# A change to a kernel

A Trainium2 kernel in raw Bass. Each change is traced through the code before it is run; then its result is given, and at the end why.

## The inputs

From the reference program:

~~~python
kernel_name = 'mk_adaln_d1_jaxref_r8_85358e'
_drawn_inputs = setup_inputs
def setup_inputs(seed: int=0):
    np.random.seed(seed)
    _w = jnp.asarray
    def _L0_attn_setup():
        import jax, jax.numpy as jnp
        import numpy as np
        B, T, D = (4, 256, 128)
        key = jax.random.key(seed)
        kx, kq, kk, kv = jax.random.split(key, 4)
        scale = 1.0 / np.sqrt(D)
        return {'x': jax.random.normal(kx, (B, T, D), dtype=jnp.float32), 'Wq': jax.random.normal(kq, (D, D), dtype=jnp.float32) * scale, 'Wk': jax.random.normal(kk, (D, D), dtype=jnp.float32) * scale, 'Wv': jax.random.normal(kv, (D, D), dtype=jnp.float32) * scale}
    _L0_attn_in = _L0_attn_setup()
    def _L0_ffn_setup():
        import jax, jax.numpy as jnp
        import numpy as np
        D = 128
        H = 256
        E = 8
        TOP_K = 2
        N_SHARED = 1
        B, S = (2, 128)
        key = jax.random.key(seed)
        ks = jax.random.split(key, 12)
        sc = 0.02
        return {'hidden': jax.random.normal(ks[0], (B, S, D), jnp.float32), 'router_w': jax.random.normal(ks[1], (D, E), jnp.float32) * sc, 'router_b': jnp.zeros((E,), jnp.float32), 'sw1': jax.random.normal(ks[2], (D, H), jnp.float32) * sc, 'sb1': jnp.zeros((H,), jnp.float32), 'sw2': jax.random.normal(ks[3], (H, D), jnp.float32) * sc, 'sb2': jnp.zeros((D,), jnp.float32), 'rw1': jax.random.normal(ks[4], (E, D, H), jnp.float32) * sc, 'rb1': jnp.zeros((E, H), jnp.float32), 'rw2': jax.random.normal(ks[5], (E, H, D), jnp.float32) * sc, 'rb2': jnp.zeros((E, D), jnp.float32)}
    _L0_ffn_in = _L0_ffn_setup()
    _L0_c = _w((lambda *s: np.random.randn(*s).astype(np.float32) * 0.05)(4, 128))
    _L0_wmod = _w((lambda *s: np.random.randn(*s).astype(np.float32) * 0.05)(128, 6 * 128) * 128 ** (-0.5))
    _d = {'L0_attn_x': _L0_attn_in['x'], 'L0_attn_Wq': _L0_attn_in['Wq'], 'L0_attn_Wk': _L0_attn_in['Wk'], 'L0_attn_Wv': _L0_attn_in['Wv'], 'L0_ffn_router_w': _L0_ffn_in['router_w'], 'L0_ffn_router_b': _L0_ffn_in['router_b'], 'L0_ffn_sw1': _L0_ffn_in['sw1'], 'L0_ffn_sb1': _L0_ffn_in['sb1'], 'L0_ffn_sw2': _L0_ffn_in['sw2'], 'L0_ffn_sb2': _L0_ffn_in['sb2'], 'L0_ffn_rw1': _L0_ffn_in['rw1'], 'L0_ffn_rb1': _L0_ffn_in['rb1'], 'L0_ffn_rw2': _L0_ffn_in['rw2'], 'L0_ffn_rb2': _L0_ffn_in['rb2'], 'L0_c': _L0_c, 'L0_wmod': _L0_wmod}
    _x0 = _d['L0_attn_x']
    _d['L0_attn_x'] = jax.random.normal(jax.random.fold_in(jax.random.key(seed), 1), (4, 512, 128), dtype=_x0.dtype)
    del _x0
    return _d
def setup_inputs(seed=0):
    import zlib
    import numpy as np
    out = dict(_drawn_inputs(seed))
    spreads = {'L0_ffn_router_b': (0.0, 0.8),
     'L0_ffn_sb1': (0.0, 0.8),
     'L0_ffn_sb2': (0.0, 0.287),
     'L0_ffn_rb1': (0.0, 0.8),
     'L0_ffn_rb2': (0.0, 0.8)}
    factors = {'L0_ffn_router_w': 8.0,
     'L0_ffn_sw1': 6.067,
     'L0_ffn_sw2': 5.556,
     'L0_ffn_rw1': 8.0,
     'L0_ffn_rw2': 8.0}
    for name, (base, spread) in spreads.items():
        noise = np.random.default_rng([zlib.crc32(name.encode()), seed]).standard_normal(out[name].shape)
        drawn = base * np.exp(spread * noise) if base else spread * noise
        out[name] = jnp.asarray(drawn.astype(out[name].dtype))
    for name, factor in factors.items():
        out[name] = (out[name] * factor).astype(out[name].dtype)
    return out
~~~

## The kernel

This version passes the check below. Parts that the changes do not touch are left out, as marked.

~~~python
import concourse.bass as bass
from concourse import mybir
from contextlib import ExitStack
import math
F32 = mybir.dt.float32
F32R = mybir.dt.float32r
ALU = mybir.AluOpType
ACT = mybir.ActivationFunctionType
AX = mybir.AxisListType
P = 128
EPS = 1e-5
def adaln_attention_moe(nc, x, early, late, router_b, w1, w2, rb2, out):
    B, S, D = x.shape
    T = S // P
    E = rb2.shape[0]
    NE = E + 1
    HC = w1.shape[2] // P
    NK = NE * HC
    assert D == P and S == 512 and w1.shape[1] == NE
    SCALE = float(D) ** -0.5
    HB = 2
# ... lines 22 to 33 stand in the diff
    H2_LO_LATE = ((B - 2, 19), (B - 1, 35))
# ... lines 35 to 41 stand in the diff
        def sem(name):
            return ctx.enter_context(nc.semaphore(name))
        def full(t):
            return t.bitcast(F32)
        early_sb = sb("early_sb", [P, early.shape[1]])
        late_sb = sb("late_sb", [P, late.shape[1]])
        c_t = early_sb[:, 0:B]
        wmod = early_sb[:, B:B + 6 * D].rearrange("p (m n) -> p m n", m=6)
        o = 0
# ... lines 51 to 57 stand in the diff
        rb2_sb = sb("rb2_sb", [KW, D])
        rb2_hi = sb("rb2_hi", [KW, D], F32R)
        rb2_st = sb("rb2_st", [KW, D], F32R)
        ident = sb("ident", [P, P])
        order = sb("order", [P, E])
        half = sb("half", [P, T])
        euler = sb("euler", [P, T, E])
        w_sb = sb("w_sb", [P, 2 * NE * HC * P])
        w1_sb = w_sb[:, 0:NE * HC * P].rearrange("p (e n) -> p e n", e=NE)
        w2_sb = w_sb[:, NE * HC * P:].rearrange("p (e n) -> p e n", e=NE)
        w1_hi = sb("w1_hi", [P, NE, HC * P], F32R)
# ... lines 69 to 99 left out
        ht = sb("ht", [P, 3, S])
        ht_hi = sb("ht_hi", [P, 2, S], F32R)
        ht_lo = sb("ht_lo", [P, 2, S], F32R)
        q_f = sb("q_f", [P, PLAIN, S])
        q_hi = sb("q_hi", [P, 2, S], F32R)
        q_lo = sb("q_lo", [P, 2, S], F32R)
        nmax = sb("nmax", [P, B, T])
        rsum = sb("rsum", [P, B, T])
        rinv = sb("rinv", [P, B, T])
        n_mid = sb("n_mid", [P, T, D])
        p_sb = sb("p_sb", [P, T, S])
        pt_sb = sb("pt_sb", [P, HB, T, HT * P])
        n2_sb = sb("n2_sb", [P, T, D])
        lg = sb("lg", [P, B, T, E])
        le = sb("le", [P, B, T, E])
        ex = sb("ex", [P, B, T, E])
        es = sb("es", [P, T])[:]
# ... lines 117 to 128 stand in the diff
        SL = 4
        act_sb = p_sb
        t_sb = pt_sb[:].rearrange("p a k q -> p (a k q)").rearrange("p (a s) -> p a s", a=SL)
        t_hi = sb("t_hi", [P, SL, S], F32R)
        t_lo = sb("t_lo", [P, SL, S], F32R)
        out_sb = x_sb[:, 0:2]
        y_sb = x_sb[:, 2:4].rearrange("p b t d -> p b (t d)")
        bank = [ctx.enter_context(nc.psum_tensor(f"bank{i}", [P, 512], F32)) for i in range(8)]
        s_ps, t_ps = bank[0:2], bank[2:4]
        a_ps, q_ps, c_ps, o_ps = bank[4:8]
        x_ps = (c_ps, o_ps)
        hid_ps = bank[0:AHEAD]
        acc_ps = bank[6:8]
        y_last_ps = (a_ps, q_ps)
        def in_q_bank(n, width, count):
# ... lines 144 to 149 stand in the diff
        chosen = (chosen_first, in_q_bank(3, E, T))
        wt = in_q_bank(4, E, T)
        er = in_q_bank(5, T, 1)[:, 0]
        lmax = in_q_bank(6, T, B)
        early_in = sem("early_in")
        x_in = [sem(f"x_in{b}") for b in range(B)]
        late_in = sem("late_in")
        small_in = sem("small_in")
        w1_in = sem("w1_in")
        w2_in = sem("w2_in")
        stored = [sem(f"stored{i}") for i in range(2)]
        stored_last = sem("stored_last")
        consts_ready = sem("consts_ready")
# ... lines 163 to 205 left out
        var_eps2_ready = sem("var_eps2_ready")
        rstd2_ready = sem("rstd2_ready")
        n2_ready = sem("n2_ready")
        n2_transposed = sem("n2_transposed")
        h2_ready = sem("h2_ready")
        h2_hi_ready = sem("h2_hi_ready")
        h2_lo_ready = sem("h2_lo_ready")
        router_mm = sem("router_mm")
        logits_ready = sem("logits_ready")
        route_steps_done = sem("route_steps_done")
        router_exp_ready = sem("router_exp_ready")
# ... lines 217 to 225 stand in the diff
        wb_in = {e: sem(f"wb_in{e}") for e in range(1, NE)}
        weighed_ready = sem("weighed_ready")
        t_hi_ready = sem("t_hi_ready")
        t_lo_ready = sem("t_lo_ready")
        accumulated = sem("accumulated")
        y_ready = sem("y_ready")
        y_transposed = sem("y_transposed")
        out_ready = sem("out_ready")
        SEQ = [(b, k) for b in range(B - 1) for k in range(NK)]
        SEQ += [(B - 1, k) for k in range(HC, NK)] + [(B - 1, k) for k in range(HC)]
        block = ctx.enter_context(nc.Block())
        HALVES = (slice(0, HT * P), slice(HT * P, S))
        def q_pieces(b):
            return tuple(zip((q_ps[:, HALVES[0]], c_ps[:, HALVES[1]]), HALVES)) if b == 0 else ((q_ps[:], slice(0, S)),)
# ... lines 240 to 242 left out
            return b + 1 + (n if b == 0 else 1)
        def weighed(K):
            return sum(k >= HC for b, k in SEQ[:K + 1])
        @block.sync
        def _(sp):
            def load_x(b):
                sp.dma_start(x_sb[:, b], x[b].rearrange("(p t) d -> p t d", t=T)).then_inc(x_in[b], 16)
            load_x(0)
            sp.dma_start(early_sb[:], early).then_inc(early_in, 16)
            sp.dma_start(late_sb[:], late).then_inc(late_in, 16)
            for b in range(1, B):
# ... lines 254 to 266 stand in the diff
                for e in range(1, NE):
                    if b:
# ... lines 269 to 275 stand in the diff
            def store_half(h):
                ts = slice(h * HT, (h + 1) * HT)
                sp.wait_ge(out_ready, B + h)
                sp.dma_start(out[B - 1].rearrange("(p t) d -> p t d", t=T)[:, ts], out_sb[:, (B - 1) % 2, ts]).then_inc(stored_last, 16)
            for b in range(B):
                spread_weights(b)
                if b:
                    store(b - 1)
            for h in range(HB):
                store_half(h)
            for i in range(2):
                sp.wait_ge(stored[i], 16 * ((B - i) // 2))
            sp.wait_ge(stored_last, 16 * HB)
# ... lines 289 to 294 stand in the diff
                i = pool.memset(order[:, e:e + 1], float(E - e))
# ... lines 296 to 302 stand in the diff
                pool.wait_ge(ves, b + 1)
                pool.tensor_tensor(rstd[:, n, b], ve[:, n, b], half[:], ALU.pow).then_inc(rss, 1)
                pool.wait_ge(rss, b + 1)
            def norm1(b):
                rsqrt_var(0, b, var_eps1_ready, rstd1_ready)
                if b < 2:
                    return
                normalise(0, b, x_sb, (), 0, n_sb[:, b], n_ready)
            def normalise(n, b, src, readers, read, dst, done):
                pool.tensor_tensor(n_mid[:], src[:, b], mv[:, n, b, :, 0:1].to_broadcast([P, T, D]), ALU.subtract).then_inc(centred, 1)
                pool.wait_ge(centred, b - 1 if n == 0 else b + B - 1)
                for reader in readers:
                    pool.wait_ge(reader, read)
                pool.tensor_tensor(dst, n_mid[:], rstd[:, n, b, :, None].to_broadcast([P, T, D]), ALU.mult).then_inc(done, 1)
# ... lines 317 to 322 left out
            def h2_split_lo(b):
                pool.wait_ge(h2_hi_ready, b + 1)
                pool.tensor_tensor(h2_lo[:, b], h2[:, b % 2], full(h2_hi[:, b]), ALU.subtract).then_inc(h2_lo_ready, 1)
            def weights_lo(e):
                pool.wait_ge(w_hi_ready, e + 1)
                pool.tensor_tensor(w1_lo[:, e], w1_sb[:, e], full(w1_hi[:, e]), ALU.subtract)
                pool.tensor_tensor(w2_lo[:, e], w2_sb[:, e], full(w2_hi[:, e]), ALU.subtract).then_inc(w_lo_ready, 1)
# ... lines 330 to 333 left out
            pool.tensor_tensor(wv_ga[:], wv[:, None].to_broadcast([P, B, D]), ga[:, :, None].to_broadcast([P, B, D]),
                               ALU.mult).then_inc(wv_ga_ready, 1)
            for u in range(U):
# ... lines 337 to 339 left out
                if u in (U - 4, U - 2):
                    norm2((u - U + 4) // HB)
                if u == U - 3:
# ... lines 343 to 353 left out
        def _(act):
            act.wait_ge(early_in, 16)
            act.activation(silu_e[:], c_t, ACT.Exp, scale=-1.0).then_inc(silu_exp_ready, 1)
            def ht_make(b):
                if b == 0:
                    act.wait_ge(cols1_ready, 1)
                    act.wait_ge(n0_half_transposed, 1)
                    act.activation(ht[:, 0, HALVES[0]], a_ps[:, HALVES[0]], ACT.Identity, scale=ca1[:, 0:1],
# ... lines 362 to 365 left out
                else:
# ... lines 367 to 370 left out
                    act.activation(ht[:, b % 3], a_ps[:], ACT.Identity, scale=ca1[:, b:b + 1], bias=cols[:, SA, b:b + 1]).then_inc(ht_ready, 1)
                if b >= PLAIN:
# ... lines 373 to 377 left out
                    act.activation(ht_hi[:, b % 2], ht[:, b % 3], ACT.Copy).then_inc(ht_hi_ready, 1)
            def q_split_hi(b):
# ... lines 380 to 383 left out
                for n, (ps, cs) in enumerate(q_pieces(b)):
                    act.wait_ge(q_ready, q_count(b, n))
                    act.activation(q_f[:, b, cs] if b < PLAIN else q_hi[:, b % 2, cs], ps, ACT.Copy).then_inc(q_hi_ready, 1)
# ... lines 387 to 393 left out
            def pt_evict(n):
# ... lines 395 to 398 left out
                act.activation(pt_sb[:, u % 2, :, i * P:(i + 1) * P], t_ps[n % 2][:].rearrange("p (k q) -> p k q", k=T),
                               ACT.Copy).then_inc(pt_ready, 1)
            def h2_make(b):
# ... lines 402 to 404 left out
                    act.wait_ge(h2_lo_ready, b - 1)
                    act.wait_ge(router_mm, b - 1)
                act.activation(h2[:, b % 2], a_ps[:], ACT.Identity, scale=cb1[:, b:b + 1], bias=cols[:, SB, b:b + 1]).then_inc(h2_ready, 1)
                act.wait_ge(h2_ready, b + 1)
                act.activation(h2_hi[:, b], h2[:, b % 2], ACT.Copy).then_inc(h2_hi_ready, 1)
            def weights_hi(e):
                if e == 0:
                    act.wait_ge(w1_in, 16)
                    act.wait_ge(w2_in, 16)
                act.activation(w1_hi[:, e], w1_sb[:, e], ACT.Copy)
                act.activation(w2_hi[:, e], w2_sb[:, e], ACT.Copy).then_inc(w_hi_ready, 1)
# ... lines 416 to 426 stand in the diff
                b, first = u // HB, u % HB == 0
                for i in range(HT):
                    if i == 0 and first and 0 < b < B - 1:
                        ht_make(b + 1)
                    if u:
                        pt_evict(HT * (u - 1) + i)
                    if i == 0 and not first and b + 1 < B:
                        q_split_hi(b + 1)
                    if i == 0 and u == U - 2:
                        router_exp(0)
                    if u == 0 and i == 1:
                        ht_make(1)
                    if u < U:
# ... lines 440 to 447 stand in the diff
                    act.wait_ge(wv_ga_transposed, 1)
                    act.activation(wvt_ga[:], o_ps[:].rearrange("p (b d) -> p b d", b=B), ACT.Copy).then_inc(wvt_ga_ready, 1)
                if 2 <= u < U - 1:
                    for e in range(NE * (u - 2) // (U - 3), NE * (u - 1) // (U - 3)):
                        weights_hi(e)
            def gelus(K):
                b, k = SEQ[K]
                act.wait_ge(hidden_ready, K + 1)
                if K >= SL:
                    if SEQ[K - SL][1] < HC:
                        act.wait_ge(t_hi_ready, K - SL + 1)
# ... lines 459 to 462 left out
            def split_hi(K):
# ... lines 464 to 468 left out
                if K >= SL:
                    act.wait_ge(accumulated, K - SL + 1)
                    act.wait_ge(t_lo_ready, K - SL + 1)
                src = act_sb if k < HC else t_sb
                act.activation(t_hi[:, K % SL], src[:, K % SL], ACT.Copy).then_inc(t_hi_ready, 1)
            def y_evac(b, cs=slice(0, S)):
                act.wait_ge(accumulated, (b + 1) * NK)
                if b >= 2:
                    act.wait_ge(y_transposed, b - 1)
                act.activation(y_sb[:, b % 2, cs], acc_ps[b % 2][:, cs], ACT.Identity, scale=gb[:, b:b + 1],
                               bias=gbb2[:, b:b + 1]).then_inc(y_ready, 1)
            for K in range(HC):
                gelus(K)
                split_hi(K)
            gelus(HC)
            for K in range(HC, B * NK):
                b, k = divmod(K, NK)
                if K + 1 < B * NK:
                    gelus(K + 1)
                for late, when in H2_LATE:
# ... lines 489 to 496 stand in the diff
                y_evac(B - 1, slice(h * HT * P, (h + 1) * HT * P))
        @block.vector
        def _(dve):
            def layer_stats(n, b, src, sts, t0, t1):
                for t in range(t0, t1):
                    i = dve.bn_stats(stats[:, n, b, t], src[:, b, t])
                i.then_inc(sts, 1)
            def layer_mean_var(n, b, sts, mvs, ves):
                dve.wait_ge(sts, (b + 1) * (1 if n == 0 else HB))
                for t in range(T):
# ... lines 507 to 509 left out
                dve.tensor_scalar(ve[:, n, b], mv[:, n, b, :, 1], EPS, None, ALU.add).then_inc(ves, 1)
# ... lines 511 to 514 left out
            def norm1(b, t0, t1):
                dve.wait_ge(rstd1_ready, b + 1)
                for t in range(t0, t1):
                    i = dve.tensor_scalar(n_sb[:, b, t], x_sb[:, b, t], mv[:, 0, b, t, 0:1], rstd[:, 0, b, t:t + 1],
                                          ALU.subtract, ALU.mult)
# ... lines 520 to 523 left out
            def ht_split_lo(b):
# ... lines 525 to 527 left out
                dve.tensor_tensor(ht_lo[:, b % 2], ht[:, b % 3], full(ht_hi[:, b % 2]), ALU.subtract).then_inc(ht_lo_ready, 1)
            def q_split_lo(b):
# ... lines 530 to 532 left out
                dve.tensor_tensor(q_lo[:, b % 2], q_ps[:], full(q_hi[:, b % 2]), ALU.subtract).then_inc(q_lo_ready, 1)
            def value_evict(b):
                dve.wait_ge(values_mm, b + 1)
                dve.tensor_copy(v_sb[:, b].rearrange("p t d -> p (t d)"), a_ps[:]).then_inc(values_ready, 1)
# ... lines 537 to 543 left out
            def residual(u):
# ... lines 545 to 547 left out
                for t in range(t0, t0 + HT):
                    i = dve.scalar_tensor_tensor(x1_sb[:, b, t], x_ps[u % 2][:, (t - t0) * D:(t - t0 + 1) * D], rinv[:, b, t:t + 1],
                                                 x_sb[:, b, t], ALU.mult, ALU.add)
# ... lines 551 to 557 left out
            def norm2(b, t):
                if t == 0:
                    dve.wait_ge(rstd2_ready, b + 1)
                    dve.wait_ge(n2_transposed, b)
                i = dve.tensor_scalar(n2_sb[:, t], x1_sb[:, b, t], mv[:, 1, b, t, 0:1], rstd[:, 1, b, t:t + 1], ALU.subtract, ALU.mult)
                if t == T - 1:
                    i.then_inc(n2_ready, 1)
            def h2_split_lo(b):
                dve.wait_ge(h2_hi_ready, b + 1)
                dve.tensor_tensor(h2_lo[:, b], h2[:, b % 2], full(h2_hi[:, b]), ALU.subtract).then_inc(h2_lo_ready, 1)
            def router_logits(b):
# ... lines 569 to 576 stand in the diff
                dve.tensor_tensor(le[:, b], lg[:, b], lmax[:, b, :, None].to_broadcast([P, T, E]), ALU.subtract).then_inc(logits_less_max_ready, 1)
            def router_steps(b):
                count = [ROUTE_STEPS * b]
                def step(make, *args):
                    if count[0]:
                        dve.wait_ge(route_steps_done, count[0])
                    make(*args).then_inc(route_steps_done, 1)
                    count[0] += 1
                def by_token(a):
                    return a[:, :, None].to_broadcast([P, T, E])
                dve.wait_ge(router_exp_ready, b + 1)
                step(dve.tensor_reduce, es, ex[:, b], AX.X, ALU.add)
                yield
                step(dve.reciprocal, er, es)
                yield
                step(dve.tensor_tensor, pr, ex[:, b], by_token(er), ALU.mult)
                yield
                for n, left in enumerate((pr, pr_left)):
                    step(dve.tensor_reduce, top, left, AX.X, ALU.max)
                    yield
                    step(dve.tensor_tensor, is_top, left, by_token(top), ALU.is_ge)
                    yield
                    step(dve.tensor_tensor, is_top, is_top, order[:, None].to_broadcast([P, T, E]), ALU.mult)
                    yield
                    step(dve.tensor_reduce, first_of, is_top, AX.X, ALU.max)
                    yield
                    step(dve.tensor_tensor, chosen[n], is_top, by_token(first_of), ALU.is_equal)
                    yield
                    if n == 0:
                        step(dve.scalar_tensor_tensor, pr_left, chosen[0], -2.0, pr, ALU.mult, ALU.add)
                        yield
                step(dve.tensor_tensor, chosen[0], chosen[0], chosen[1], ALU.add)
                yield
# ... lines 610 to 628 stand in the diff
            dve.wait_ge(silu_steps, 1)
            dve.reciprocal(silu_r[:], silu_d[:]).then_inc(silu_steps, 1)
            dve.wait_ge(silu_steps, 2)
            dve.tensor_tensor(silu_s[:], silu_r[:], c_t, ALU.mult).then_inc(silu_steps, 1)
            norm1(0, 0, HT)
            dve.wait_ge(modulation_mm, 1)
            dve.tensor_copy(cols[:, SA:GA + 1], t_ps[0][:, 0:3 * B].rearrange("p (m b) -> p m b", m=3)).then_inc(cols_ready, 1)
            dve.wait_ge(cols_ready, 1)
            dve.tensor_scalar(ca1[:], cols[:, CA], 1.0, None, ALU.add).then_inc(cols1_ready, 1)
            norm1(0, HT, T)
            dve.wait_ge(g_ready, 1)
            dve.tensor_scalar(g_f[:], q_ps[:, 0:D], SCALE, None, ALU.mult).then_inc(g_split_steps, 1)
            stats1(1)
            def gate_columns(n, m):
                dve.tensor_scalar(g_sign[:, n], cols[:, m], 0.0, 2.0, ALU.is_ge, ALU.mult).then_inc(g_cols_steps, 1)
                dve.wait_ge(g_cols_steps, 4 * n + 1)
                dve.tensor_scalar(g_unit[:, n], g_sign[:, n], -1.0, None, ALU.add).then_inc(g_cols_steps, 1)
# ... lines 646 to 650 left out
            def g_split():
# ... lines 652 to 654 left out
                dve.tensor_tensor(g_lo[:], g_f[:], full(g_hi[:]), ALU.subtract).then_inc(g_split_steps, 1)
            def set_up(u):
# ... lines 657 to 665 left out
                if u == 2:
# ... lines 667 to 669 left out
                    dve.tensor_scalar(cb1[:], cols[:, CB], 1.0, None, ALU.add).then_inc(cols1_ready, 1)
# ... lines 671 to 673 left out
                if u == 3:
# ... lines 675 to 677 left out
                    dve.tensor_copy(rb2_st[0:64], full(rb2_hi[0:64]))
                    dve.tensor_tensor(rb2_st[64:KW], rb2_sb[64:KW], full(rb2_hi[64:KW]), ALU.subtract).then_inc(rb2_steps, 1)
# ... lines 680 to 683 left out
            for u in range(U + 1):
                b, first = u // HB, u % HB == 0
                if u < U:
                    row_max(HT * u)
                    if u == U - 2:
                        route_on(ROUTE_ATTENTION[0])
                    if u == U - 1:
                        route_on(ROUTE_ATTENTION[2])
# ... lines 692 to 713 left out
                if u == U - 2:
                    route_on(ROUTE_ATTENTION[1])
                if u >= 2:
                    residual(u - 2)
                    stats2(u - 2)
                if not first and b + 3 < B:
                    stats1(b + 3)
                if u < U:
                    set_up(u)
                if u == U - 3:
                    router_logits(0)
# ... lines 725 to 731 stand in the diff
                if k < HC:
                    return
                e = k // HC
                dve.wait_ge(gelu_ready, K + 1)
                dve.wait_ge(wb_in[e], 16 * (b + 1))
                if K >= SL:
                    dve.wait_ge(t_hi_ready, K - SL + 1)
                    dve.wait_ge(t_lo_ready, K - SL + 1)
                elif K == HC:
                    dve.wait_ge(context_ready, U)
                dve.tensor_tensor(t_sb[:, K % SL], act_sb[:, K % SL], wb[b % 2][:, e - 1], ALU.mult).then_inc(weighed_ready, 1)
            def split_lo(K):
                k = SEQ[K][1]
                dve.wait_ge(t_hi_ready, K + 1)
                if K >= SL:
                    dve.wait_ge(accumulated, K - SL + 1)
                src = act_sb if k < HC else t_sb
                dve.tensor_tensor(t_lo[:, K % SL], src[:, K % SL], full(t_hi[:, K % SL]), ALU.subtract).then_inc(t_lo_ready, 1)
            def output(b):
# ... lines 751 to 753 left out
                dve.tensor_tensor(out_sb[:, b % 2].rearrange("p t d -> p (t d)"), a_ps[:],
                                  x1_sb[:, b].rearrange("p t d -> p (t d)"), ALU.add).then_inc(out_ready, 1)
            def output_half(h):
# ... lines 757 to 760 left out
                dve.tensor_tensor(out_sb[:, (B - 1) % 2, ts], y_last_ps[h][:, 0:HT * P].rearrange("p (t d) -> p t d", t=HT),
                                  x1_sb[:, B - 1, ts], ALU.add).then_inc(out_ready, 1)
            split_lo(0)
            residual(U - 1)
            split_lo(1)
            stats2(U - 1)
            for K in range(1, B * NK):
                b, k = divmod(K, NK)
                if K + 1 < B * NK:
                    weigh(K + 1)
                if b + 1 < B:
                    if b and k == ROUTE_AT[b]:
                        route = router_steps(b + 1)
                    if b == 0 or k >= ROUTE_AT[b]:
                        next(route, None)
                if K > 1:
                    split_lo(K)
                for late, when in LOGITS_LATE:
                    if K == when + 1:
                        router_logits(late)
# ... lines 781 to 788 stand in the diff
                    if K == when:
                        h2_split_lo(late)
                if b and k == 6:
                    output(b - 1)
            for h in range(HB):
                output_half(h)
        @block.tensor
        def _(pe):
            def product(ps, lhs, rhs, start=True, stop=True):
                pe.matmul(ps, lhs[0], rhs[0], start=start, stop=False)
                pe.matmul(ps, lhs[0], rhs[1], start=False, stop=False)
# ... lines 800 to 806 stand in the diff
                    pe.wait_ge(values_ready, b - 1)
                for t in range(T):
                    if b == 0 and t < T - 1:
                        pe.wait_ge(n0_tile_ready, t + 1)
                    else:
                        pe.wait_ge(n_ready, b + 1)
                    ps = o_ps if b == 0 and t >= HT else a_ps
                    i = pe.transpose(ps[:, t * P:(t + 1) * P], n_sb[:, b, t], ident[:])
                    if b == 0 and t == HT - 1:
                        i.then_inc(n0_half_transposed, 1)
                i.then_inc(n_transposed, 1)
            def q_project(b):
# ... lines 819 to 828 left out
                else:
# ... lines 830 to 836 left out
                    product(q_ps[:], (g_hi[:], g_lo[:]), (ht_hi[:, b % 2], ht_lo[:, b % 2])).then_inc(q_ready, 1)
# ... lines 838 to 852 left out
            def p_transposes(n):
# ... lines 854 to 858 left out
                for k in range(T):
                    i = pe.transpose(t_ps[n % 2][:, k * P:(k + 1) * P], p_sb[:, n % T, k * P:(k + 1) * P], ident[:])
                i.then_inc(p_transposed, 1)
            def values(b):
# ... lines 863 to 866 left out
                if b == B - 1:
                    pe.wait_ge(h2_ready, 1)
                for k in range(T):
                    i = pe.matmul(a_ps[:, k * D:(k + 1) * D], ht[:, b % 3, k * P:(k + 1) * P], wvt_ga[:, b], start=True, stop=True)
# ... lines 871 to 876 left out
                    pe.wait_ge(x1_ready, u - 1)
                elif u == 1:
                    pe.wait_ge(cols_ready, 2)
                for t in range(HT):
                    for k in range(T):
                        i = pe.matmul(x_ps[u % 2][:, t * D:(t + 1) * D], pt_sb[:, u % 2, k, t * P:(t + 1) * P], v_sb[:, b, k],
                                      start=(k == 0), stop=(k == T - 1))
                i.then_inc(context_ready, 1)
            def n2_transposes(b):
                pe.wait_ge(n2_ready, b + 1)
                pe.wait_ge(ht_ready, B)
# ... lines 888 to 895 stand in the diff
                    i = pe.transpose(a_ps[:, t * P:(t + 1) * P], n2_sb[:, t], ident[:])
                i.then_inc(n2_transposed, 1)
            def router(b):
                pe.wait_ge(h2_ready, b + 1)
                if b == 0:
                    pe.wait_ge(q_lo_ready, split_count(B - 1))
# ... lines 902 to 925 stand in the diff
            filler(4, HT * P)
            filler(1, P)
            pe.wait_ge(silu_steps, 3)
            modulation(t_ps[0], (SA, CA, GA))
            pe.wait_ge(late_in, 16)
            pe.matmul(q_ps[:, 0:D], wq, wk, start=True, stop=True).then_inc(g_ready, 1)
            n_transposes(0)
            q_project(0)
            for u in range(U + 1):
                b, first = u // HB, u % HB == 0
                for i in range(HT):
                    if i == 0 and first and 0 < b < B - 1:
                        n_transposes(b + 1)
                    if u < U:
# ... lines 940 to 946 left out
                    if i == 0 and u in (U - 3, U - 1):
                        n2_transposes((u - U + 3) // HB)
                if u == 0:
                    n_transposes(1)
                    pe.wait_ge(wv_ga_ready, 1)
                    for n in range(B):
                        i = pe.transpose(o_ps[:, n * D:(n + 1) * D], wv_ga[:, n], ident[:])
                    i.then_inc(wv_ga_transposed, 1)
                if u == 1:
                    modulation(o_ps, (SB, CB, GB))
                if u >= 2:
                    context(u - 2)
# ... lines 959 to 965 stand in the diff
                e, c = divmod(k, HC)
                if K % NK == 0:
                    pe.wait_ge(h2_hi_ready, b + 1)
                    pe.wait_ge(h2_lo_ready, b + 1)
                if b == 0 and c == 0:
                    pe.wait_ge(w_lo_ready, e + 1)
                if K < 2:
                    pe.wait_ge(probs_ready, T * B - 1 + K)
                elif K < AHEAD:
                    pe.wait_ge(pt_ready, T * B - 3 + K)
                else:
# ... lines 977 to 979 left out
            def accumulate(K):
                b, k = SEQ[K]
                e, c = divmod(k, HC)
                if K == 0:
                    pe.wait_ge(x1_ready, U - 1)
                if K == NK:
                    pe.wait_ge(x1_ready, U)
                if K % NK == 0 and b >= 2:
                    pe.wait_ge(y_ready, b - 1)
                pe.wait_ge(t_hi_ready, K + 1)
                pe.wait_ge(t_lo_ready, K + 1)
                cs = slice(c * D, (c + 1) * D)
                i = product(acc_ps[b % 2][:], (w2_hi[:, e, cs], w2_lo[:, e, cs]), (t_hi[:, K % SL], t_lo[:, K % SL]),
# ... lines 993 to 1005 stand in the diff
                    i = pe.transpose(a_ps[:, t * P:(t + 1) * P], y_sb[:, b % 2, t * P:(t + 1) * P], ident[:])
                i.then_inc(y_transposed, 1)
            def y_transposes_half(h):
                pe.wait_ge(y_ready, B + h)
                pe.wait_ge(out_ready, B - 1)
                pe.wait_ge(logits_ready, B)
                for t in range(HT):
                    n = h * HT + t
                    i = pe.transpose(y_last_ps[h][:, t * P:(t + 1) * P], y_sb[:, (B - 1) % 2, n * P:(n + 1) * P], ident[:])
                i.then_inc(y_transposed, 1)
            hidden(0)
            hidden(1)
            context(U - 1)
            hidden(2)
            hidden(3)
            for K in range(B * NK):
                b, k = divmod(K, NK)
# ... lines 1023 to 1030 stand in the diff
                for late, when in LOGITS_LATE:
# ... lines 1032 to 1038 stand in the diff
            for h in range(HB):
                y_transposes_half(h)
def kernel(L0_attn_x, L0_attn_Wq, L0_attn_Wk, L0_attn_Wv, L0_ffn_router_w, L0_ffn_router_b, L0_ffn_sw1, L0_ffn_sb1,
           L0_ffn_sw2, L0_ffn_sb2, L0_ffn_rw1, L0_ffn_rb1, L0_ffn_rw2, L0_ffn_rb2, L0_c, L0_wmod):
    import numpy as np
    import concourse.bacc as bacc
    from concourse.bass_utils import run_bass_kernel_spmd
    f = lambda a: np.asarray(a)
    E, D, H = f(L0_ffn_rw1).shape
    hc = H // P
    w1 = np.concatenate([f(L0_ffn_sw1)[None], f(L0_ffn_rw1)]).transpose(1, 0, 2)
# ... lines 1050 to 1056 stand in the diff
        "w1": w1, "w2": w2.reshape(P, E + 1, hc * D), "rb2": f(L0_ffn_rb2),
    }
    arrays = {k: np.ascontiguousarray(v) for k, v in arrays.items()}
    nc = bacc.Bacc("TRN2", target_bir_lowering=False, num_devices=1)
    args = [nc.dram_tensor(n, a.shape, mybir.dt.from_np(a.dtype), kind="ExternalInput").ap() for n, a in arrays.items()]
    out = nc.dram_tensor("out", arrays["x"].shape, F32, kind="ExternalOutput").ap()
    adaln_attention_moe(nc, *args, out)
    r = run_bass_kernel_spmd(nc, [arrays], core_ids=[0])
    return r.results[0]["out"]
~~~

## The check

Each version is built for the chip and then run in the instruction-level simulator with its race detector on. The run must end, and the outputs must be finite and agree with the reference within bounds. A version can fail by a data race, a semaphore race, a deadlock, NaN or inf, wrong values, a read of memory that it has not written, or a refusal by the build. The simulator fills memory that was never written with NaN and refuses most reads of bytes that still belong to an earlier tile.

## Change 1, to the kernel above

~~~diff
--- before.py
+++ after.py
@@ -22,12 +22,13 @@
     HT = T // HB
     U = B * HB
     KW = 64 + E
-    WHOLE = 96
+    G = 32
+    WHOLE, HI, LO = range(3)
     PLAIN = 2
     H2_LATE = ((B - 2, 0), (B - 1, 26))
     LOGITS_LATE = ((B - 2, 14), (B - 1, 31))
     VALUES_AT = {(1, 0): 0, (3, 0): 1, (HB * 2, HT - 1): 2, (U - 2, 0): 3}
-    ROUTE_ATTENTION = (6, 6, 6)
+    ROUTE_ATTENTION = (6, 6, 7)
     ROUTE_PASSAGE = (2, 4)
     WEIGHTS_LO = ((), (), (0,), (1,), (2,), (3, 4), (5, 6), ())
     NORM2_LAST = 20
@@ -35,7 +36,7 @@
     AHEAD = 4
     ROUTE_STEPS = 18
     ROUTE_AT = (0, 3, 2)
-    WT_AT = (12, 12, 11)
+    BIAS_AT = 8
     with ExitStack() as ctx:
         def sb(name, shape, dt=F32):
             return ctx.enter_context(nc.sbuf_tensor(name, shape, dt))
@@ -51,7 +52,7 @@
         wq = late_sb[:, o:o + D]; o += D
         wk = late_sb[:, o:o + D]; o += D
         wv = late_sb[:, o:o + D]; o += D
-        router_w = late_sb[:, o:o + E]; o += E
+        router_w = late_sb[:, o:o + G]; o += G
         b1 = late_sb[:, o:o + NK].rearrange("p (e c) -> p e c", c=HC); o += NK
         sb2 = late_sb[:, o:o + 1]
         rb_sb = sb("rb_sb", [P, E])
@@ -117,12 +118,13 @@
         top = sb("top", [P, T])[:]
         first_of = sb("first_of", [P, T])[:]
         chosen_first = sb("chosen_first", [P, T, E])[:]
-        wst = sb("wst", [P, T, WHOLE + E])
+        lgt = sb("lgt", [P, T, G])
+        wst = sb("wst", [P, 3, T, G])
+        wst_t = sb("wst_t", [P, 3, P])
         wt_t = sb("wt_t", [KW, 2, S], F32R)
-        wt_rows = sb("wt_rows", [WHOLE + E, 2, S])
         wb_even = sb("wb_even", [P, E, S])
         wb = (wb_even, w_sb[:, 0:E * S].rearrange("p (e s) -> p e s", e=E))
-        wt_dram = nc.dram_tensor("wt_dram", [B, E, S], F32).ap()
+        wt_dram = nc.dram_tensor("wt_dram", [B, 3, G, S], F32).ap()
         h2 = sb("h2", [P, 2, S])
         h2_hi = sb("h2_hi", [P, B, S], F32R)
         h2_lo = sb("h2_lo", [P, B, S], F32R)
@@ -144,6 +146,7 @@
             o = (B + n) * T * E
             t = q_ps[:, o:o + count * width]
             return t.rearrange("p (n w) -> p n w", n=count)
+        logits_ps = q_ps[:, 0:T * G].rearrange("p (t g) -> p t g", t=T)
         pr = in_q_bank(0, E, T)
         pr_left = in_q_bank(1, E, T)
         is_top = in_q_bank(2, E, T)
@@ -217,9 +220,10 @@
         logit_max_ready = sem("logit_max_ready")
         logits_less_max_ready = sem("logits_less_max_ready")
         wst_ready = sem("wst_ready")
-        wst_transposed = sem("wst_transposed")
-        wt_rows_ready = sem("wt_rows_ready")
-        wt_t_ready = sem("wt_t_ready")
+        logits_turned = sem("logits_turned")
+        wst_turned = sem("wst_turned")
+        wt_split_stored = sem("wt_split_stored")
+        wt_t_in = sem("wt_t_in")
         hidden_ready = sem("hidden_ready")
         gelu_ready = sem("gelu_ready")
         wt_stored = sem("wt_stored")
@@ -254,13 +258,24 @@
                 load_x(b)
             sp.dma_start(w1_sb, w1).then_inc(w1_in, 16)
             sp.dma_start(w2_sb, w2).then_inc(w2_in, 16)
-            sp.wait_ge(consts_ready, 5)
+            sp.wait_ge(consts_ready, 6)
             for q in (0, 32, 64):
                 sp.dma_start(rb2_sb[q:q + E, :], rb2).then_inc(small_in, 16)
             sp.dma_start(rb_sb[:], router_b.to_broadcast([P, E])).then_inc(small_in, 16)
+            def load_split(b):
+                sp.wait_ge(wt_split_stored, 32 * (b + 1))
+                if b >= 2:
+                    sp.wait_ge(accumulated, (b - 1) * NK)
+                for q, kind in ((0, HI), (32, LO), (64, HI)):
+                    sp.dma_start(full(wt_t[q:q + E, b % 2]), wt_dram[b, kind, 0:E]).then_inc(wt_t_in, 16)
             def spread_weights(b):
-                sp.wait_ge(wt_rows_ready, b + 1)
-                sp.dma_start(wt_dram[b], wt_rows[WHOLE:WHOLE + E, b % 2]).then_inc(wt_stored, 16)
+                sp.wait_ge(wst_turned, b + 1)
+                for kind in range(3):
+                    sp.dma_start(wt_dram[b, kind].rearrange("g (t n) -> t g n", t=T),
+                                 wst_t[:, kind]).then_inc(
+                        wt_stored if kind == WHOLE else wt_split_stored, 16)
+                if b:
+                    load_split(b)
                 sp.wait_ge(wt_stored, 16 * (b + 1))
                 if b == 1:
                     sp.wait_ge(w_lo_ready, NE)
@@ -269,7 +284,9 @@
                         sp.wait_ge(wb_in[e], 16 * b)
                     if b >= 2:
                         sp.wait_ge(weighed_ready, (b - 1) * (NK - HC) - (NE - 1 - e) * HC)
-                    sp.dma_start(wb[b % 2][:, e - 1], wt_dram[b, e - 1:e].to_broadcast([P, S])).then_inc(wb_in[e], 16)
+                    sp.dma_start(wb[b % 2][:, e - 1], wt_dram[b, WHOLE, e - 1:e].to_broadcast([P, S])).then_inc(wb_in[e], 16)
+                if b == 0:
+                    load_split(b)
             def store(b):
                 sp.wait_ge(out_ready, b + 1)
                 sp.dma_start(out[b].rearrange("(p t) d -> p t d", t=T), out_sb[:, b % 2]).then_inc(stored[b % 2], 16)
@@ -289,6 +306,7 @@
         @block.gpsimd
         def _(pool):
             pool.memset(wst[:], 0.0).then_inc(filler_ready, 1)
+            pool.memset(full(wt_t[:]), 0.0).then_inc(consts_ready, 1)
             pool.memset(half[:], -0.5).then_inc(consts_ready, 1)
             pool.memset(ident[:], 0.0).then_inc(consts_ready, 1)
             for e in range(E):
@@ -296,7 +314,7 @@
             i.then_inc(consts_ready, 1)
             pool.memset(rb2_sb[:], 0.0).then_inc(consts_ready, 1)
             pool.memset(euler[:], math.e).then_inc(consts_ready, 1)
-            pool.wait_ge(consts_ready, 5)
+            pool.wait_ge(consts_ready, 6)
             pool.affine_select(out=ident[:], in_=ident[:], compare_op=ALU.not_equal, fill=1.0, base=0,
                                pattern=[[-1, P]], channel_multiplier=1).then_inc(consts_ready, 1)
             def rsqrt_var(n, b, ves, rss):
@@ -416,11 +434,6 @@
             def router_exp(b):
                 act.wait_ge(logits_less_max_ready, b + 1)
                 act.activation(ex[:, b], le[:, b], ACT.Exp).then_inc(router_exp_ready, 1)
-            def weight_rows(b):
-                act.wait_ge(wst_transposed, b + 1)
-                if b >= 2:
-                    act.wait_ge(wt_stored, 16 * (b - 1))
-                act.activation(wt_rows[WHOLE:, b % 2], a_ps[WHOLE:WHOLE + E, :], ACT.Copy).then_inc(wt_rows_ready, 1)
             ht_make(0)
             q_split_hi(0)
             for u in range(U + 1):
@@ -440,8 +453,6 @@
                         exps(HT * u + i)
                     if i == 0 and u in (U - 3, U - 1):
                         h2_make((u - U + 3) // HB)
-                if u == U - 1:
-                    weight_rows(0)
                 if u == U:
                     router_exp(1)
                 if u == 0:
@@ -489,8 +500,6 @@
                     if K == when + 2:
                         h2_make(late)
                 split_hi(K)
-                if b + 1 < B and k == WT_AT[b] + 2:
-                    weight_rows(b + 1)
                 if b and k == 2:
                     y_evac(b - 1)
             for h in range(HB):
@@ -569,8 +578,9 @@
                 dve.wait_ge(router_mm, b + 1)
                 if b == 0:
                     dve.wait_ge(small_in, 64)
-                dve.tensor_tensor(lg[:, b], q_ps[:, b * T * E:(b + 1) * T * E].rearrange("p (t e) -> p t e", t=T),
-                                  rb_sb[:, None, :].to_broadcast([P, T, E]), ALU.add).then_inc(logits_ready, 1)
+                dve.transpose(lgt[:].rearrange("p t g -> p (t g)"), q_ps[:, 0:T * G]).then_inc(logits_turned, 1)
+                dve.wait_ge(logits_turned, b + 1)
+                dve.tensor_tensor(lg[:, b], lgt[:, :, 0:E], rb_sb[:, None, :].to_broadcast([P, T, E]), ALU.add).then_inc(logits_ready, 1)
                 dve.wait_ge(logits_ready, b + 1)
                 dve.tensor_reduce(lmax[:, b], lg[:, b], AX.X, ALU.max).then_inc(logit_max_ready, 1)
                 dve.wait_ge(logit_max_ready, b + 1)
@@ -610,19 +620,20 @@
                 step(dve.tensor_tensor, wt, chosen[0], pr, ALU.mult)
                 yield
                 if b:
-                    dve.wait_ge(wst_transposed, b)
-                step(dve.tensor_copy, wst[:, :, 0:E].bitcast(F32R), wt)
+                    dve.wait_ge(wst_turned, b)
+                step(dve.tensor_copy, wst[:, HI, :, 0:E].bitcast(F32R), wt)
                 yield
-                dve.tensor_copy(wst[:, :, 64:64 + E].bitcast(F32R), wt)
-                step(dve.tensor_copy, wst[:, :, WHOLE:WHOLE + E], wt)
+                step(dve.tensor_copy, wst[:, WHOLE, :, 0:E], wt)
                 assert count[0] == ROUTE_STEPS * (b + 1)
-                dve.tensor_tensor(wst[:, :, 32:32 + E].bitcast(F32R), wt, wst[:, :, 0:E], ALU.subtract).then_inc(wst_ready, 1)
+                dve.tensor_tensor(wst[:, LO, :, 0:E].bitcast(F32R), wt, wst[:, HI, :, 0:E], ALU.subtract).then_inc(wst_ready, 1)
                 yield
-            def weights_t(b):
-                dve.wait_ge(wt_rows_ready, b + 1)
-                if b >= 2:
-                    dve.wait_ge(accumulated, (b - 1) * NK)
-                dve.tensor_copy(wt_t[:, b % 2], a_ps[0:KW, :]).then_inc(wt_t_ready, 1)
+                dve.wait_ge(route_steps_done, count[0])
+                dve.wait_ge(wst_ready, b + 1)
+                if b:
+                    dve.wait_ge(wt_stored, 16 * b)
+                    dve.wait_ge(wt_split_stored, 32 * b)
+                dve.transpose(wst_t[:].rearrange("p k n -> p (k n)"), wst[:].rearrange("p k t g -> p (k t g)")).then_inc(wst_turned, 1)
+                yield
             stats1(0)
             dve.wait_ge(silu_exp_ready, 1)
             dve.tensor_scalar(silu_d[:], silu_e[:], 1.0, None, ALU.add).then_inc(silu_steps, 1)
@@ -725,7 +736,6 @@
                 if u == U - 1:
                     router_logits(1)
                     route = router_steps(1)
-            weights_t(0)
             row_sums(U - 1)
             def weigh(K):
                 b, k = SEQ[K]
@@ -781,8 +791,6 @@
                 if b + 1 < B:
                     if b and k >= ROUTE_AT[b]:
                         next(route, None)
-                    if k == WT_AT[b] + 3:
-                        weights_t(b + 1)
                 if NORM2_LAST <= K < NORM2_LAST + T:
                     norm2(B - 1, K - NORM2_LAST)
                 for late, when in H2_LO_LATE:
@@ -800,7 +808,7 @@
                 return pe.matmul(ps, lhs[1], rhs[0], start=False, stop=stop)
             def n_transposes(b):
                 if b == 0:
-                    pe.wait_ge(consts_ready, 6)
+                    pe.wait_ge(consts_ready, 7)
                 else:
                     pe.wait_ge(ht_ready, b)
                 if b >= 2:
@@ -888,8 +896,6 @@
                 pe.wait_ge(values_ready, B - 1 if b == 0 else B)
                 if b:
                     pe.wait_ge(h2_ready, b)
-                if b >= 2:
-                    pe.wait_ge(wt_t_ready, b - 1)
                 if b == B - 1:
                     pe.wait_ge(out_ready, 1)
                 for t in range(T):
@@ -902,24 +908,14 @@
                 else:
                     pe.wait_ge(wst_ready, b)
                 for t in range(T):
-                    i = pe.matmul(q_ps[:, (b * T + t) * E:(b * T + t + 1) * E], h2[:, b % 2, t * P:(t + 1) * P], router_w, start=True, stop=True)
+                    i = pe.matmul(q_ps[t * G:(t + 1) * G, 0:T * G], router_w, h2[:, b % 2, t * P:(t + 1) * P], start=True, stop=True)
                 i.then_inc(router_mm, 1)
-            def w_transposes(b):
-                pe.wait_ge(wst_ready, b + 1)
-                pe.wait_ge(h2_ready, min(b + 2, B))
-                if b:
-                    pe.wait_ge(wt_t_ready, b)
-                if b >= 2:
-                    pe.wait_ge(out_ready, b - 1)
-                for t in range(T):
-                    i = pe.transpose(a_ps[0:WHOLE + E, t * P:(t + 1) * P], wst[:, t], ident[:])
-                i.then_inc(wst_transposed, 1)
             def modulation(ps, parts):
                 for n, m in enumerate(parts):
                     i = pe.matmul(ps[:, n * B:(n + 1) * B], wmod[:, IN_WMOD[m]], silu_s[:], start=True, stop=True)
                 i.then_inc(modulation_mm, 1)
             def filler(n, width):
-                zeros = wst[:].rearrange("p t n -> p (t n)")
+                zeros = wst[:].rearrange("p k t g -> p (k t g)")
                 for _ in range(n):
                     pe.matmul(s_ps[0][:, 0:width], zeros[:, 0:P], zeros[:, 0:width], start=True, stop=True)
             pe.wait_ge(filler_ready, 1)
@@ -959,7 +955,6 @@
                 if u == U - 3:
                     router(0)
                 if u == U - 1:
-                    w_transposes(0)
                     router(1)
             def hidden(K):
                 b, k = SEQ[K]
@@ -993,13 +988,13 @@
                             start=(K % NK == 0), stop=(K % NK == NK - 1))
                 i.then_inc(accumulated, 1)
             def expert_bias(b):
-                pe.wait_ge(wt_t_ready, b + 1)
+                pe.wait_ge(wt_t_in, 48 * (b + 1))
                 if b == 0:
                     pe.wait_ge(rb2_steps, 2)
                 pe.matmul(acc_ps[b % 2][:], rb2_st[:], wt_t[:, b % 2], start=False, stop=False)
             def y_transposes(b):
                 pe.wait_ge(y_ready, b + 1)
-                pe.wait_ge(wt_t_ready, min(b + 2, B))
+                pe.wait_ge(h2_ready, min(b + 3, B))
                 if b:
                     pe.wait_ge(out_ready, b)
                 for t in range(T):
@@ -1023,8 +1018,6 @@
                 n = K + AHEAD
                 if n < B * NK:
                     hidden(n)
-                if b + 1 < B and k == WT_AT[b]:
-                    w_transposes(b + 1)
                 for late, when in H2_LATE:
                     if K == when:
                         n2_transposes(late)
@@ -1032,7 +1025,7 @@
                     if K == when:
                         router(late)
                 accumulate(K)
-                if k == 3:
+                if k == BIAS_AT:
                     expert_bias(b)
                 if b and k == 4:
                     y_transposes(b - 1)
@@ -1050,7 +1043,7 @@
     w2 = np.concatenate([f(L0_ffn_sw2)[None], f(L0_ffn_rw2)]).reshape(E + 1, hc, P, D).transpose(2, 0, 1, 3)
     b1 = np.concatenate([f(L0_ffn_sb1)[None], f(L0_ffn_rb1)]).reshape(E + 1, hc, P).transpose(2, 0, 1)
     early = np.concatenate([f(L0_c).T, f(L0_wmod)], axis=1)
-    late = np.concatenate([f(L0_attn_Wq), f(L0_attn_Wk), f(L0_attn_Wv), f(L0_ffn_router_w),
+    late = np.concatenate([f(L0_attn_Wq), f(L0_attn_Wk), f(L0_attn_Wv), np.pad(f(L0_ffn_router_w), ((0, 0), (0, 32 - E))),
                            b1.reshape(P, -1), f(L0_ffn_sb2)[:, None]], axis=1)
     arrays = {
         "x": f(L0_attn_x), "early": early, "late": late, "router_b": f(L0_ffn_router_b)[None],
~~~

### Trace

1. The diff, in order.
   - Constants: `G = 32`, `WHOLE, HI, LO`, `ROUTE_ATTENTION` ending in 7; `BIAS_AT = 8` replaces `WT_AT`.
   - `router_w` grows to 32 columns of `late_sb`.
   - SBUF: `lgt`, `wst [P,3,T,G]` and `wst_t` come; `wt_rows` goes. `wt_dram` becomes `[B,3,G,S]`. `logits_ps` names columns 0:128 of `q_ps`.
   - Semaphores: `logits_turned`, `wst_turned`, `wt_split_stored` and `wt_t_in` replace the old three.
   - SP: `load_split`, three stores per batch, and `consts_ready` 6.
   - Pool: a memset of `wt_t`. ACT: `weight_rows` removed.
   - DVE: two 32×32 transposes; `weights_t` removed.
   - PE: router matmuls have operands swapped; `w_transposes` and its waits are removed; `expert_bias` waits on `wt_t_in` at k=8; `y_transposes` waits on `h2_ready`.
   - Host: the router weight is padded to 32.

2. Does the layout survive block transposes? The matmul puts expert j of token (tile a, n) at `q_ps[32a+j, n]`. The Trainium skill's VectorE page says the engine transposes independent 32×32 blocks. So `lgt[32a+i, c, j]` is expert j of token (tile a, n=32c+i). This differs from the former partition-token layout, but routing works per token, so any placement serves. The second transpose gives `wst_t[32a+g, kind, 32c+j]` = expert g of token (tile a, 32c+j). The store `"g (t n) -> t g n"` puts that at row g, column 128a+n, the h2 order. Values agree.

3. Is every byte written before use? `np.pad` makes router columns 8:32 zero, so all 128×128 of `logits_ps` is written by four 32-row outputs at partitions 0, 32, 64 and 96. The memset of `wst[:]` covers the columns beyond E that the second transpose reads. `wt_t` is cleared before the loads into rows 0, 32 and 64, so the 72-row bias matmul reads defined rows. `filler` needs 256 of 384 columns. This closes.

4. Counts: memsets of `wt_t`, `half`, `ident`, `order`, `rb2_sb` and `euler` give 6, and the affine select gives 7. SP, Pool and PE are raised to match. Route yields: 3 + 6 + 5 + add + wt + HI + LO + transpose = 19 = 6+6+7. Steps number 18, as `ROUTE_STEPS` says.

5. Operands: VectorE reads one PSUM input and writes SBUF. The F32R buffer is loaded by DMA through `full(...)`, so nothing casts on SP. The store pairs a `[4,32,128]` view with a `[128,128]` source; the element counts match, and the Trainium skill does not say whether the builder wants equal shapes.

6. Does `q_ps` collide? Scratch starts at `(B + n) * T * E` = 128, just past the logits. `router(b)` waits `wst_ready` b, incremented after LO, the last routing access of that bank in batch b-1. The following transpose is SBUF only. The same bank is therefore not shared in time.

7. `a_ps` after the removed waits: `y_transposes(0)` at K=22 waits `h2_ready` 3; `n2_transposes(3)` at K=26 waits `out_ready` 1; `y_transposes(1)` waits `h2_ready` 4 and `out_ready` 1. Readers are ordered before each overwrite.

8. Reuse of `wst`, `wst_t` and `wt_t`: HI waits `wst_turned` b; the transpose waits `wt_stored` 16b and `wt_split_stored` 32b; `load_split(2)` and `load_split(3)` wait `accumulated` 18 and 36, which follow `expert_bias(0)` and `expert_bias(1)`. The bytes are safe. No cycle appears: batch 1's accumulation needs batch 1's weights, which SP has loaded before it waits for 36.

9. Can `pe.wait_ge(wt_t_in, 48 * (b + 1))` be met by the next batch's loads? One semaphore serves all batches, and SP never waits on it between them, unlike `sp.wait_ge(wb_in[e], 16 * b)`. So the next batch's loads must be ordered behind the PE wait through `wst_turned`.
   - Batch 0 against 1: batch 1's route advances at most 2+4 in the passage, then once per K from 1, so its 19th step is no earlier than K=13. `weigh(14)` comes first and waits `gelu_ready` 15, hence `hidden(14)`, issued in PE trip K=10. `expert_bias(0)` sits in trip 8, so its wait has passed. Ordered.

10. Batch 1 against 2: from k=3 there are two `next` calls per trip. Eighteen are spent in trips 3 to 11, and the 19th is the first call at k=12, K=30. `weigh(31)` before it needs `hidden(31)`, issued in PE trip 27. `expert_bias(1)` is in trip 26. Ordered.

11. Batch 2 against 3: `ROUTE_AT[2]` = 2, so 18 calls go in trips k=2 to 10, and the 19th is the first call at k=11, K=47. `weigh(48)` before it needs `hidden(48)`, issued in PE trip K=44. In that trip `hidden(n)` comes first, then `accumulate(44)`, then `expert_bias(2)` since 44 = 36+8. So `hidden(48)` precedes the wait for 144 and proves nothing about it.
    - Other waits of DVE: `split_lo(46)` needs `accumulated` 43; `weigh(48)` needs `t_hi_ready` 45, whose `split_hi(44)` needs `accumulated` 41. Neither passes `accumulate(44)`.
    - SP: `store(1)` needs `out_ready` 2, from K=42. `load_split(3)` needs `wt_split_stored` 128 and `accumulated` 36. None follows `expert_bias(2)`.

12. Does something else prove batch 2's own three loads complete? DVE's `wb_in[6]` ≥ 48 in `weigh(48)` shows that a later SP DMA landed; whether it also shows that batch 2's increments of `wt_t_in` landed is doubtful. The DMA page of the Trainium skill says completion is not FIFO per issuing engine, and warns that DMAs in flight sharing one semaphore can fill each other's count. So 144 can be reached as 96 plus part of batch 2 plus part of batch 3.

13. Ranking. Values, layout, PSUM sharing and space (the new tiles are smaller than the removed ones) hold. The unsettled builder point is the DMA shape pair. The fault that follows from the printed lines is the `wt_t_in` wait for 144, which batch 3's increments are not ordered behind. In time, batch 2's loads are issued long before, so values would probably be right; a detector working from ordering should report a semaphore race there.

Verdict before the run: it fails with a semaphore race (chance of passing: 33 in 100).

### Result

The version failed with a semaphore race.

~~~text
SemaphoreRace: SP (I-152) increments semaphore 173:wt_t_in from 144 to 160 and is not ordered after PE (I-2845)'s wait for it >= 144, which can be met by SP (I-116) (incremented it to 112), SP (I-117) (incremented it to 128), SP (I-118) (incremented it to 144) and also by SP (I-117) (incremented it to 128), SP (I-118) (incremented it to 144) and this update: on hardware the wait may pass after either.
~~~

## Trying a fix

Step 11 found this fault. SP's I-152 is a batch 3 load raising `wt_t_in` from 144 to 160; PE's I-2845 is `expert_bias(2)` waiting for 144. `load_split` must wait until all earlier loads are counted before issuing more, as `wb_in` does.

~~~diff
--- before.py
+++ after.py
@@ -264,4 +264,6 @@
             sp.dma_start(rb_sb[:], router_b.to_broadcast([P, E])).then_inc(small_in, 16)
             def load_split(b):
+                if b:
+                    sp.wait_ge(wt_t_in, 48 * b)
                 sp.wait_ge(wt_split_stored, 32 * (b + 1))
                 if b >= 2:
~~~

Batch 3's loads now leave SP only after `wt_t_in` reached 144, so their increments follow every increment that PE's wait counted; waits for 48 and 96 gain the same order. SP waits only for loads it has already issued, so no cycle arises. Counts and space stay unchanged. The waits on `wt_split_stored` and `wt_stored` precede the next batch's stores. A second fault hidden behind the reported race is the remaining risk, and it weighs little. Chance of passing: 88 in 100.

The patched version passed the check.

The run confirms that holding back SP's later loads removes the reported race; it was not on a chip. The patch cures the fault and keeps the change. `load_split(1)` and `load_split(2)`, already ordered, also gain waits. "must wait until all earlier loads are counted" is too strong: making `load_split(3)` wait for `accumulated` 46, after `expert_bias(2)`, would also order the increments.

## Why change 1 failed

The rule is in the DMA page of the Trainium skill: completion is not FIFO, and DMAs in flight sharing a semaphore can fill each other's count. Before the change DVE wrote `wt_t` in `weights_t` and raised `wt_t_ready` once per batch, in queue order. By the orders that the message reports, the count does not show PE that all three batch 2 loads into `wt_t[:, 0]` have landed. Whether a chip would meet this depends on timing and on how the DMAs spread over its engines, and it was not run.

The trace in hindsight. The trace's verdict was right. Step 11 decided it, by placing `hidden(48)` before `expert_bias(2)` inside PE trip 44. Step 12 added the second composition of the count, which the message confirms. As to the count, both steps hold.

Step 9 is too strict where it says that the next batch's loads must be ordered behind the PE wait through `wst_turned`: order behind the increments which that wait counts serves as well, and the patch makes that order. It takes the passage's 2+4 advances from `ROUTE_PASSAGE`, whose use stands in left-out lines. Its conclusion that batches 0 and 1 are ordered fits a message that names only batch 2's wait.

The patched version keeps the store that pairs `[4,32,128]` with `[128,128]`, so the builder accepts it, which settles the doubt in steps 5 and 13.

To carry over. When a change moves double-buffered data onto DMAs that share one counting semaphore, check for each batch that the next batch's increments are ordered behind the consumer's wait, or behind the increments which that wait counts, not merely that the buffer slot is free. Follow the issue order inside the consumer's loop trip, since work issued before the wait proves nothing about it.
